# A change to a kernel

A Trainium2 kernel in Tile for eight cores. Each change is traced through the code before it is run; then its result is given, and at the end why.

## The inputs

From the reference program:

~~~python
kernel_name = 'mk_perceiver_d1_seqx_r4_2c4d3d'
~~~

The reference program's inputs, by name, type and shape, before any split over the cores:

~~~text
x: bfloat16 [32, 64, 256]
ctx_1024: bfloat16 [32, 1601, 256]
fside_1x16xSxS2_0: bfloat16 [1, 16, 64, 1601]
L0_xattn_wq: bfloat16 [256, 16, 16]
L0_xattn_bq: bfloat16 [16, 16]
L0_xattn_wk: bfloat16 [256, 16, 16]
L0_xattn_bk: bfloat16 [16, 16]
L0_xattn_wv: bfloat16 [256, 16, 16]
L0_xattn_bv: bfloat16 [16, 16]
L0_xattn_wo: bfloat16 [16, 16, 256]
L0_xattn_bo: bfloat16 [256]
L0_attn_Wq: bfloat16 [256, 2048]
L0_attn_Wk: bfloat16 [256, 256]
L0_attn_Wv: bfloat16 [256, 256]
L0_attn_Wg: bfloat16 [256, 96]
L0_attn_Wo: bfloat16 [2048, 256]
L0_ffn_W_router: bfloat16 [256, 8]
L0_ffn_b_router: bfloat16 [8]
L0_ffn_W1: bfloat16 [8, 256, 1024]
L0_ffn_b1: bfloat16 [8, 1024]
L0_ffn_W2: bfloat16 [8, 1024, 256]
L0_ffn_b2: bfloat16 [8, 256]
~~~

## The kernel

This version passes the check below.

~~~python
import contextlib
import numpy as np
import ml_dtypes
from concourse import bass, mybir
BF = mybir.dt.bfloat16
F32 = mybir.dt.float32
ACT = mybir.ActivationFunctionType
ALU = mybir.AluOpType
AX = mybir.AxisListType
NB = 4
S = 64
D = 256
LK = 1601
NKT = 13
KEYS0 = [k * 128 for k in range(12)] + [LK - 128]
EPS = 1e-5
NRING = 5
FILL = [4000] * 7 + [2800] * 21
def input_shard_spec():
    every = ("core_a", "core_b", "hbm")
    return {"x": (every, None, None), "ctx_1024": (every, None, None)}
def _constants():
    ident = np.eye(128, dtype=np.float32)
    r = np.arange(128)
    qmask = np.stack([((r % 64) // 16 == hh) * 0.25 for hh in range(4)], 1)
    em = np.stack([((r // 16) % 2 == e) * 1.0 for e in range(2)], 1)
    tail = (r >= 128 - (LK - 1536)).astype(np.float32)[:, None]
    key, b = r % 64, r // 64
    q = np.arange(64)
    cm = np.zeros((128, 2, 64), np.float32)
    for bb in range(2):
        cm[:, bb, :] = (b[:, None] == bb) & (q[None, :] >= key[:, None])
    mean = np.stack([(b == bb) / 64.0 for bb in range(2)], 1)
    sel = np.zeros((128, 2, 2, 128), np.float32)
    for bb in range(2):
        for rr in range(2):
            sel[63 + 64 * bb, bb, rr, 64 * rr : 64 * rr + 64] = 1.0
    cols = np.concatenate([qmask, em, tail], 1).astype(np.float32)
    big = np.concatenate(
        [ident, cm.reshape(128, -1), mean, sel.reshape(128, -1)], 1
    ).astype(ml_dtypes.bfloat16)
    return cols, big
def kernel(tc, ins, outs):
    nc = tc.nc
    PE, ACTE, DVE, POOL, SP = nc.tensor, nc.scalar, nc.vector, nc.gpsimd, nc.sync
    out = outs[0]
    x_d = ins["x"].rearrange("b s d -> (b s) d")
    ctx_d = ins["ctx_1024"]
    bias_d = ins["fside_1x16xSxS2_0"].rearrange("o h q k -> (o h q) k")
    cols_np, big_np = _constants()
    cols_d = nc.inline_tensor(cols_np, name="kc_cols")
    big_d = nc.inline_tensor(big_np, name="kc_big")
    with contextlib.ExitStack() as st:
        cp = st.enter_context(tc.sbuf_pool(name="consts", bufs=1))
        wp = st.enter_context(tc.sbuf_pool(name="work", bufs=2))
        lgp = st.enter_context(tc.psum_pool(name="lgp", bufs=2))
        avp = st.enter_context(tc.psum_pool(name="avp", bufs=1))
        pp = st.enter_context(tc.psum_pool(name="pp", bufs=3))
        st.enter_context(tc.manual_schedule(engines={mybir.EngineType.PE, mybir.EngineType.Activation, mybir.EngineType.DVE}))
        def ppt(shape, dt=F32):
            return pp.tile(shape, dt, name="pp_t", tag="pp")
        def wide(shape, dt=F32):
            return lgp.tile(shape, dt, name="lg", tag="lg")
        def wload(name, ap, shape, eng=SP):
            t = cp.tile(shape, BF, name=name)
            eng.dma_start(out=t[:], in_=ap)
            return t
        def w2d(n):
            a = ins[n]
            return a.rearrange("d h k -> d (h k)") if len(a.shape) == 3 else a
        def tpm(n):
            return w2d(n).rearrange("(t p) m -> p t m", p=128)
        ctxT = {}
        def load_ctx(b):
            t = wp.tile([128, 2, NKT * 128], BF, name="ctxT", tag="ctxT")
            SP.dma_start_transpose(out=t[:, :, 0:1536], in_=ctx_d[b, 0:1536, :])
            SP.dma_start_transpose(out=t[:, :, 1536:1664], in_=ctx_d[b, LK - 128 : LK, :])
            ctxT[b] = t
        big = cp.tile([128, big_np.shape[1]], BF, name="big")
        x_sb = cp.tile([128, 2, D], BF, name="x_sb")
        cols = cp.tile([128, cols_np.shape[1]], F32, name="cols")
        eb = cp.tile([128, NKT, 1024], BF, name="eb", tag="eb")
        ACTE.dma_start(out=x_sb[:], in_=x_d.rearrange("(h p) d -> p h d", p=128))
        wk0 = wload("wk0", tpm("L0_xattn_wk"), [128, 2, 256], ACTE)
        ACTE.dma_start(out=big[:, 0:128], in_=big_d[:, 0:128])
        wq0 = wload("wq0", tpm("L0_xattn_wq"), [128, 2, 256], ACTE)
        wv = wload("wv", tpm("L0_xattn_wv"), [128, 2, 256], ACTE)
        ctxT[0] = wp.tile([128, 2, NKT * 128], BF, name="ctxT", tag="ctxT")
        SP.dma_start_transpose(out=ctxT[0][:, :, 0:512], in_=ctx_d[0, 0:512, :])
        ident = big[:, 0:128]
        cmask = big[:, 128:256].rearrange("p (b q) -> p b q", b=2)
        meanc = big[:, 256:258]
        selc = big[:, 258:770].rearrange("p (b r m) -> p b r m", b=2, r=2)
        stage = cp.tile([70, 128], BF, name="stage")
        for i, n in enumerate(("L0_xattn_bk", "L0_xattn_bq")):
            v = ins[n].rearrange("(g c h) k -> c g (h k)", g=2, c=2)
            POOL.dma_start(
                out=stage[64 + 2 * i : 66 + 2 * i, :].rearrange("c (g r) -> c g r", g=2), in_=v
            )
        POOL.dma_start(out=stage[68:70, :], in_=ins["L0_xattn_bv"].rearrange("(a h) k -> a (h k)", a=2))
        POOL.dma_start(out=stage[0:64, :], in_=ins["L0_ffn_b1"].rearrange("e (c p) -> (e c) p", p=128))
        POOL.dma_start(out=cols[:], in_=cols_d[:, :])
        def load_bias(k, n):
            k0 = KEYS0[k]
            SP.dma_start_transpose(out=eb[:, k : k + n, :], in_=bias_d[:, k0 : k0 + 128 * n])
        load_bias(0, 2)
        SP.dma_start_transpose(out=ctxT[0][:, :, 512:1536], in_=ctx_d[0, 512:1536, :])
        SP.dma_start_transpose(out=ctxT[0][:, :, 1536:1664], in_=ctx_d[0, LK - 128 : LK, :])
        load_bias(2, 4)
        load_ctx(1)
        SP.dma_start(out=big[:, 128:], in_=big_d[:, 128:])
        load_bias(6, 6)
        load_bias(12, 1)
        wo = wload("wo", ins["L0_xattn_wo"].rearrange("(a h) k f -> (h k) a f", a=2), [128, 2, 256])
        bo = wload("bo", ins["L0_xattn_bo"].rearrange("(o f) -> o f", o=1), [1, 256])
        load_ctx(2)
        aWk = wload("aWk", tpm("L0_attn_Wk"), [128, 2, 256])
        aWv = wload("aWv", tpm("L0_attn_Wv"), [128, 2, 256])
        aWg = wload("aWg", tpm("L0_attn_Wg"), [128, 2, 96])
        aWq = wload("aWq", tpm("L0_attn_Wq"), [128, 2, 2048])
        aWo = wload("aWo", ins["L0_attn_Wo"].rearrange("(m p) f -> p m f", p=128), [128, 16, 256])
        fWr = wload("fWr", tpm("L0_ffn_W_router"), [128, 2, 8])
        fbr = wload("fbr", ins["L0_ffn_b_router"].rearrange("(o f) -> o f", o=1), [1, 8])
        fb2 = wload("fb2", ins["L0_ffn_b2"][:, :], [8, 256])
        load_ctx(3)
        w1_v = ins["L0_ffn_W1"].rearrange("e (t p) f -> e p t f", p=128)
        w2_v = ins["L0_ffn_W2"].rearrange("e (c p) f -> e p c f", p=128)
        Wt = {}
        def load_expert(key, e):
            w1 = wp.tile([128, 2, 1024], BF, name="W1", tag="W1", bufs=NRING)
            w2 = wp.tile([128, 8, 256], BF, name="W2", tag="W2", bufs=NRING)
            SP.dma_start(out=w1[:], in_=w1_v[e])
            SP.dma_start(out=w2[:], in_=w2_v[e])
            Wt[key] = (w1, w2)
        for e in range(NRING):
            load_expert((0, e), e)
        ones = cp.tile([128, 128], BF, name="ones")
        DVE.memset(ones[:], 1.0)
        epsc = cp.tile([128, 2], F32, name="epsc")
        DVE.memset(epsc[:, 0:1], EPS)
        DVE.memset(epsc[:, 1:2], -0.5)
        wk = cp.tile([128, 2, 2, 128], BF, name="wk")
        wq = cp.tile([128, 2, 2, 128], BF, name="wq")
        for dst, src in ((wk, wk0), (wq, wq0)):
            for t in range(2):
                DVE.tensor_copy(
                    dst[:, t].rearrange("p c (g r) -> p c g r", g=2),
                    src[:, t].rearrange("p (g c r) -> p c g r", g=2, c=2))
        bcol = cp.tile([128, 70], F32, name="bcol")
        b1c = lambda e, c: bcol[:, e * 8 + c : e * 8 + c + 1]
        bkc = lambda c: bcol[:, 64 + c : 65 + c]
        bqc = lambda c: bcol[:, 66 + c : 67 + c]
        bvc = lambda c: bcol[:, 68 + c : 69 + c]
        tailm = cols[:, 6:7]
        def layernorm(xt, name):
            stt = wp.tile([128, 6], F32, name=name + "s", tag="ln_s")
            mv = wp.tile([128, 2], F32, name=name + "m", tag="ln_m")
            DVE.bn_stats(stt[:], xt)
            DVE.bn_aggr(mv[:], stt[:])
            ln = wp.tile([128, 2], F32, name=name + "l", tag="ln_l")
            POOL.tensor_tensor(ln[:, 0:1], mv[:, 1:2], epsc[:, 0:1], ALU.add)
            POOL.tensor_tensor(ln[:, 1:2], ln[:, 0:1], epsc[:, 1:2], ALU.pow)
            return mv[:, 0:1], ln[:, 1:2]
        def to_T(xn, name):
            tp = ppt([128, 2, 128], BF)
            for t in range(2):
                PE.transpose(tp[:, t, :], xn[:, 128 * t : 128 * t + 128], ident)
            r = wp.tile([128, 2, 128], BF, name=name, tag="xnT")
            DVE.tensor_copy(r[:], tp[:])
            return r
        def constants():
            stp = ppt([128, 70], BF)
            PE.transpose(stp[:], stage[:], ident[0:70, 0:70])
            DVE.tensor_copy(bcol[:], stp[:])
        Qb = cp.tile([128, 2, 4, 4, 64], BF, name="Qb")
        def queries(h):
            mean, rstd = layernorm(x_sb[:, h, :], "ln1")
            xn = wp.tile([128, D], BF, name="xn1", tag="xn")
            DVE.tensor_scalar(xn[:], x_sb[:, h, :], mean, rstd, ALU.subtract, ALU.mult)
            xnT = to_T(xn, "xn1T")
            if h == 0:
                constants()
            for c in range(2):
                qp = ppt([128, 128])
                for t in range(2):
                    PE.matmul(qp[:], lhsT=wq[:, t, c], rhs=xnT[:, t, :], start=t == 0, stop=t == 1)
                for hh in range(4):
                    DVE.tensor_scalar(
                        Qb[:, c, 2 * h : 2 * h + 2, hh, :],
                        qp[:].rearrange("p (b q) -> p b q", b=2),
                        bqc(c), cols[:, hh : hh + 1], ALU.add, ALU.mult,
                    )
        def exp_bias(k):
            ACTE.activation(eb[:, k, :], eb[:, k, :], ACT.Exp)
            if k == NKT - 1:
                DVE.tensor_scalar(eb[:, k, :], eb[:, k, :], tailm, None, ALU.mult)
        ctxo = cp.tile([128, 2, 2, NB, 64], BF, name="ctxo")
        KTs, Vs, projected = {}, {}, {}
        def project(b):
            cT = ctxT[b]
            KT = wp.tile([128, 2, NKT * 128], BF, name="KT", tag="KT", bufs=3)
            V = wp.tile([128, NKT, 256], BF, name="V", tag="V", bufs=3)
            KTs[b], Vs[b] = KT, V
            projected[b] = 0
            for n0 in range(0, NKT * 128, 512):
                n = min(512, NKT * 128 - n0)
                for c in range(2):
                    kp = ppt([128, 512])
                    for t in range(2):
                        PE.matmul(
                            kp[:, :n], lhsT=wk[:, t, c], rhs=cT[:, t, n0 : n0 + n],
                            start=t == 0, stop=t == 1,
                        )
                    DVE.tensor_scalar(KT[:, c, n0 : n0 + n], kp[:, :n], bkc(c), None, ALU.add)
                    yield 2 * n
                for k in range(n0 // 128, (n0 + n) // 128, 2):
                    m = min(2, NKT - k)
                    vp = ppt([128, 2, 256])
                    for j in range(m):
                        for t in range(2):
                            PE.matmul(
                                vp[:, j, :], lhsT=cT[:, t, (k + j) * 128 : (k + j + 1) * 128],
                                rhs=wv[:, t, :], start=t == 0, stop=t == 1,
                            )
                    if b and (k // 2) % 2:
                        ACTE.activation(V[:, k : k + m, :], vp[:, :m, :], ACT.Copy)
                    else:
                        DVE.tensor_copy(V[:, k : k + m, :], vp[:, :m, :])
                    projected[b] = k + m
                    yield 512 * m
        def logits(b, k):
            KT = KTs[b]
            lg = wide([128, 2, 512])
            for c in range(2):
                for g in range(2):
                    PE.matmul(
                        lg[:, g, 256 * c : 256 * c + 256],
                        lhsT=KT[64 * g : 64 * g + 64, c, k * 128 : k * 128 + 128],
                        rhs=Qb[64 * g : 64 * g + 64, c, b, :, :],
                        start=True, stop=True,
                    )
            E_t = wp.tile([128, 1024], BF, name="E_t", tag="E", bufs=4)
            ACTE.activation(E_t[:], lg[:].rearrange("p a n -> p (a n)"), ACT.Exp)
            return E_t
        def biased(b, k, E_t):
            eng = POOL if k % 4 == 0 and k < NKT - 1 else DVE
            eng.tensor_tensor(E_t[:], E_t[:], eb[:, k, :], ALU.mult)
        avs = {}
        def weighted(b, k, E_t):
            V = Vs[b]
            P_t = E_t[:].rearrange("p (a i n) -> p a i n", a=2, i=4)
            if k == 0:
                avs[b] = avp.tile([128, 2, 2, 2, 64], F32, name="av", tag="av")
            av = avs[b]
            for a in range(2):
                for i in range(4):
                    PE.matmul(
                        av[32 * i : 32 * i + 32, 0, a],
                        lhsT=V[:, k, (4 * a + i) * 32 : (4 * a + i) * 32 + 32],
                        rhs=P_t[:, a, i, :],
                        start=(k == 0 and a == 0), stop=k == NKT - 1, skip_group_check=True,
                    )
            for i in range(4):
                PE.matmul(
                    av[32 * i : 32 * i + 32, 1],
                    lhsT=ones[:, 0:32], rhs=P_t[:, :, i, :],
                    start=False, stop=k == NKT - 1, skip_group_check=True,
                )
            if k < NKT - 1:
                return
            sel = []
            for j in (1, 0):
                u = wp.tile([128, 2, 64], F32, name="u", tag=f"u{j}", bufs=1)
                DVE.tensor_scalar(u[:], av[:, j, :, 1, :], cols[:, 5:6], None, ALU.mult)
                DVE.scalar_tensor_tensor(u[:], av[:, j, :, 0, :], cols[:, 4:5], u[:], ALU.mult, ALU.add)
                sel.append(u)
            den, num = sel
            DVE.reciprocal(den[:], den[:])
            DVE.tensor_tensor(num[:], num[:], den[:], ALU.mult)
            for a in range(2):
                DVE.tensor_scalar(num[:, a], num[:, a], bvc(a), None, ALU.add)
            DVE.tensor_copy(ctxo[:, 0, :, b, :], num[:])
            DVE.tensor_tensor(ctxo[:, 1, :, b, :], num[:], ctxo[:, 0, :, b, :], ALU.subtract)
        x1 = cp.tile([128, 2, D], F32, name="x1")
        x2 = cp.tile([128, 2, D], F32, name="x2")
        def attn(h, big_psum):
            alloc = wide if big_psum else ppt
            U = 2 if big_psum else 1
            op = ppt([128, 256])
            for a in range(2):
                for j in range(2):
                    PE.matmul(
                        op[:], lhsT=ctxo[:, j, a, 2 * h : 2 * h + 2, :].rearrange("p b q -> p (b q)"),
                        rhs=wo[:, a, :], start=a == 0 and j == 0, stop=False,
                    )
            PE.matmul(op[:], lhsT=ones[0:1, :], rhs=bo[:], start=False, stop=True)
            DVE.tensor_tensor(x1[:, h, :], op[:], x_sb[:, h, :], ALU.add)
            mean, rstd = layernorm(x1[:, h, :], "ln2")
            xn = wp.tile([128, D], BF, name="xn2", tag="xn")
            DVE.tensor_scalar(xn[:], x1[:, h, :], mean, rstd, ALU.subtract, ALU.mult)
            yield 1280
            xT = to_T(xn, "xn2T")
            yield 256
            kp = ppt([128, 4, 128])
            for v in range(4):
                for t in range(2):
                    for r in range(2):
                        PE.matmul(kp[64 * r : 64 * r + 64, v, :], lhsT=aWk[:, t, 64 * v : 64 * v + 64],
                                  rhs=xT[:, t, :], start=t == 0, stop=t == 1)
            kT = wp.tile([128, 4, 128], BF, name="akT", tag="akT")
            DVE.tensor_copy(kT[:], kp[:])
            yield 1024
            vp = ppt([128, 512])
            for t in range(2):
                PE.matmul(vp[:, 0:256], lhsT=xT[:, t, :], rhs=aWv[:, t, :], start=t == 0, stop=t == 1)
            for t in range(2):
                PE.matmul(vp[:, 256:352], lhsT=xT[:, t, :], rhs=aWg[:, t, :], start=t == 0, stop=t == 1)
            Vx = wp.tile([128, 4, 65], BF, name="aVx", tag="aVx")
            DVE.memset(Vx[:, :, 64:65], 1.0)
            DVE.tensor_copy(Vx[:, :, 0:64], vp[:, 0:256].rearrange("p (v d) -> p v d", v=4))
            ez = wp.tile([128, 96], F32, name="ez", tag="ez")
            ACTE.activation(ez[:], vp[:, 256:352], ACT.Exp, scale=-1.0)
            DVE.tensor_scalar(ez[:], ez[:], 1.0, None, ALU.add)
            gt = wp.tile([128, 96], F32, name="gt", tag="gt")
            DVE.reciprocal(gt[:], ez[:])
            g3 = gt[:].rearrange("p (h j) -> p h j", j=3)
            gs = wp.tile([128, 32], F32, name="gs", tag="gs")
            DVE.tensor_tensor(gs[:], g3[:, :, 1], g3[:, :, 2], ALU.add)
            gc = wp.tile([128, 16, 2], BF, name="gc", tag="gc")
            DVE.tensor_copy(gc[:].rearrange("p m r -> p (m r)"), g3[:, :, 0])
            yield 700
            qT = wp.tile([128, 16, 128], BF, name="aqT", tag="aqT", bufs=1)
            for m0 in range(0, 16, 4 * U):
                qp = alloc([128, 4 * U, 128])
                for i in range(4 * U):
                    for t in range(2):
                        PE.matmul(qp[:, i, :], lhsT=aWq[:, t, 128 * (m0 + i) : 128 * (m0 + i) + 128],
                                  rhs=xT[:, t, :], start=t == 0, stop=t == 1)
                for j in range(U):
                    s_ = slice(m0 + 4 * j, m0 + 4 * j + 4)
                    if (m0 // 4 + j) % 2:
                        ACTE.activation(qT[:, s_, :], qp[:, 4 * j : 4 * j + 4], ACT.Copy, scale=0.125)
                    else:
                        DVE.tensor_scalar(qT[:, s_, :], qp[:, 4 * j : 4 * j + 4], 0.125, None, ALU.mult)
                yield 1024 * U
            pT = wp.tile([128, 4, 8, 2, 64], BF, name="apT", tag="apT", bufs=1)
            def scores(sc, c, r):
                for v in (2 * c, 2 * c + 1):
                    for b in range(2):
                        PE.matmul(
                            sc[64 * b : 64 * b + 64, 256 * (v % 2) : 256 * (v % 2) + 256],
                            lhsT=kT[64 * r : 64 * r + 64, v, 64 * b : 64 * b + 64],
                            rhs=qT[64 * r : 64 * r + 64, 4 * v : 4 * v + 4, 64 * b : 64 * b + 64],
                            start=True, stop=True,
                        )
            for c in range(2):
                for r0 in range(0, 2, U):
                    sc = alloc([128, U, 512])
                    for r in range(U):
                        scores(sc[:, r], c, r0 + r)
                    es = wp.tile([128, 8 * U, 64], BF, name="es", tag="es", bufs=1)
                    ACTE.activation(es[:].rearrange("p i q -> p (i q)"),
                                    sc[:].rearrange("p u n -> p (u n)"), ACT.Exp)
                    for b in range(2):
                        DVE.tensor_tensor(
                            pT[:, 2 * c + r0 : 2 * c + r0 + U, :, b, :],
                            es[:].rearrange("p (u i) q -> p u i q", u=U),
                            cmask[:, b, :].unsqueeze(1).unsqueeze(1).to_broadcast([128, U, 8, 64]),
                            ALU.mult)
                    yield 600 * U
            on = wp.tile([128, 32, 64], BF, name="aon", tag="aon", bufs=1)
            n0 = 0
            while n0 < 32:
                ap = alloc([128, U, 512])
                m_all = min(7 * U, 32 - n0)
                for j in range(m_all):
                    v, i, r = (n0 + j) // 8, (n0 + j) % 8 // 2, (n0 + j) % 2
                    PE.matmul(
                        ap[:, j // 7, 65 * (j % 7) : 65 * (j % 7) + 65],
                        lhsT=pT[:, v // 2 * 2 + r, 4 * (v % 2) + i].rearrange("p b q -> p (b q)"),
                        rhs=Vx[:, v, :], start=True, stop=True)
                for u in range(U):
                    m = min(7, 32 - n0 - 7 * u)
                    if m <= 0:
                        continue
                    av_ = ap[:, u, 0 : 65 * m].rearrange("p (j d) -> p j d", d=65)
                    f = wp.tile([128, 7], F32, name="af", tag="af")
                    DVE.reciprocal(f[:, :m], av_[:, :, 64])
                    DVE.tensor_tensor(f[:, :m], f[:, :m], gs[:, n0 + 7 * u : n0 + 7 * u + m], ALU.mult)
                    DVE.tensor_tensor(
                        on[:, n0 + 7 * u : n0 + 7 * u + m, :], av_[:, :, 0:64],
                        f[:, :m].unsqueeze(2).to_broadcast([128, m, 64]), ALU.mult)
                n0 += 7 * U
                yield 460 * U
            cp_ = ppt([128, 64])
            vmp = cp_[:, 0:8].rearrange("p (v b) -> p v b", v=4)
            for v in range(4):
                for r in range(2):
                    PE.matmul(vmp[64 * r : 64 * r + 64, v, :], lhsT=Vx[:, v, 0:64], rhs=meanc,
                              start=True, stop=True)
            gcp = cp_[:, 16:48].rearrange("p (b m) -> p b m", b=2)
            for b in range(2):
                for r in range(2):
                    PE.matmul(gcp[:, b], lhsT=selc[:, b, r, :], rhs=gc[:, :, r],
                              start=r == 0, stop=r == 1)
            vm = wp.tile([128, 4, 2], F32, name="vm", tag="vm")
            DVE.tensor_copy(vm[:], vmp)
            cv = wp.tile([128, 16, 2], F32, name="cv", tag="cv")
            for b in range(2):
                DVE.tensor_tensor(cv[:, :, b].rearrange("p (v i) -> p v i", v=4),
                                  gcp[:, b].rearrange("p (v i) -> p v i", v=4),
                                  vm[:, :, b : b + 1].to_broadcast([128, 4, 4]), ALU.mult)
            yield 600
            oT = wp.tile([128, 16, 128], BF, name="aoT", tag="aoT", bufs=1)
            for n0 in (0, 8):
                tp = alloc([128, 8, 128], BF)
                for j in range(8):
                    n = 2 * (n0 + j)
                    PE.transpose(tp[:, j, :], on[:, n : n + 2, :].rearrange("p a d -> p (a d)"), ident)
                if n0:
                    ACTE.activation(oT[:, n0 : n0 + 8, :], tp[:, 0:8], ACT.Copy)
                else:
                    DVE.tensor_copy(oT[:, n0 : n0 + 8, :], tp[:, 0:8])
                oe = oT[:, n0 : n0 + 8, :].rearrange("p n (b q) -> p n b q", b=2)[:, :, :, 63]
                DVE.tensor_tensor(oe, oe, cv[:, n0 : n0 + 8, :], ALU.add)
                yield 1024
            op = ppt([128, 256])
            for n0 in (0, 8):
                for n in range(n0, n0 + 8):
                    PE.matmul(op[:], lhsT=oT[:, n, :], rhs=aWo[:, n, :],
                              start=n == 0, stop=n == 15)
                yield 2048
            DVE.tensor_tensor(x2[:, h, :], op[:], x1[:, h, :], ALU.add)
        fin = cp.tile([128, 2, D], BF, name="fin")
        def ffn(h, big_psum, experts):
            alloc = wide if big_psum else ppt
            U = 2 if big_psum else 1
            mean, rstd = layernorm(x2[:, h, :], "ln3")
            xn = wp.tile([128, D], F32, name="xn3", tag="xn3", bufs=1)
            DVE.tensor_scalar(xn[:], x2[:, h, :], mean, rstd, ALU.subtract, ALU.mult)
            xh = wp.tile([128, D], BF, name="xn3h", tag="xn")
            DVE.tensor_copy(xh[:], xn[:])
            xl = wp.tile([128, D], BF, name="xn3l", tag="xnl", bufs=1)
            DVE.tensor_tensor(xl[:], xn[:], xh[:], ALU.subtract)
            yield 0
            xT = to_T(xh, "xn3T")
            xTl = to_T(xl, "xn3Tl")
            yield 512
            rp = ppt([128, 8])
            for j, xx in enumerate((xT, xTl)):
                for t in range(2):
                    PE.matmul(rp[:], lhsT=xx[:, t, :], rhs=fWr[:, t, :], start=t == 0 and j == 0, stop=False)
            PE.matmul(rp[:], lhsT=ones[0:1, :], rhs=fbr[:], start=False, stop=True)
            lgt = wp.tile([128, 8], F32, name="lgt", tag="lgt")
            DVE.tensor_copy(lgt[:], rp[:])
            top = wp.tile([128, 8], F32, name="top", tag="top")
            DVE.max(top[:], lgt[:])
            dl = wp.tile([128, 8], F32, name="dl", tag="dl")
            DVE.tensor_scalar(dl[:], lgt[:], top[:, 0:1], None, ALU.subtract)
            ex = wp.tile([128, 8], F32, name="ex", tag="ex")
            ACTE.activation(ex[:], dl[:], ACT.Exp)
            wm = wp.tile([128, 8], F32, name="wm", tag="wm")
            ws = wp.tile([128, 1], F32, name="ws", tag="ws")
            DVE.scalar_tensor_tensor(wm[:], lgt[:], top[:, 1:2], ex[:], ALU.is_ge, ALU.mult,
                                     accum_out=ws[:])
            wr = wp.tile([128, 1], F32, name="wr", tag="wr")
            DVE.reciprocal(wr[:], ws[:])
            DVE.tensor_scalar(wm[:], wm[:], wr[:], None, ALU.mult)
            wb = wp.tile([128, 8], BF, name="wb", tag="wb")
            DVE.tensor_copy(wb[:], wm[:])
            state = {"acc": x2[:, h, :]}
            def accumulate(yp, scal, last):
                if last:
                    dst = fin[:, h, :]
                else:
                    t = wp.tile([128, D], F32, name="acc", tag="acc")
                    dst = t[:]
                if scal is None:
                    DVE.tensor_tensor(dst, yp[:], state["acc"], ALU.add)
                else:
                    DVE.scalar_tensor_tensor(dst, yp[:], scal, state["acc"], ALU.mult, ALU.add)
                state["acc"] = dst
            def second(e, hT, last):
                w2 = Wt[(h, e)][1]
                yp = ppt([128, 256])
                for c in range(8):
                    PE.matmul(yp[:], lhsT=hT[:, c, :], rhs=w2[:, c, :], start=c == 0, stop=c == 7)
                accumulate(yp, wm[:, e : e + 1], last)
            prev = None
            for n, e in enumerate(experts):
                w1 = Wt[(h, e)][0]
                hT = wp.tile([128, 8, 128], BF, name="hT", tag="hT")
                for c0 in range(0, 8, 4 * U):
                    hp = alloc([128, 4 * U, 128])
                    for c in range(4 * U):
                        for t in range(2):
                            PE.matmul(
                                hp[:, c, :], lhsT=w1[:, t, (c0 + c) * 128 : (c0 + c + 1) * 128],
                                rhs=xT[:, t, :], start=t == 0, stop=t == 1)
                    for c in range(4 * U):
                        if (c0 + c) // 4:
                            ACTE.activation(hT[:, c0 + c, :], hp[:, c, :], ACT.Relu, bias=b1c(e, c0 + c))
                        else:
                            DVE.tensor_scalar(hT[:, c0 + c, :], hp[:, c, :], b1c(e, c0 + c), 0.0,
                                              ALU.add, ALU.max)
                    yield 1024 * U
                if n == 1:
                    wtp = ppt([8, 128], BF)
                    PE.transpose(wtp[:], wb[:], ident)
                    wT = wp.tile([8, 128], BF, name="wT", tag="wT")
                    DVE.tensor_copy(wT[:], wtp[:])
                if n == 2:
                    b2p = ppt([128, 256])
                    PE.matmul(b2p[:], lhsT=wT[:], rhs=fb2[:], start=True, stop=True)
                    accumulate(b2p, None, False)
                if prev is not None:
                    second(*prev, False)
                    yield 2048
                prev = (e, hT)
                nxt = NEXT_LOAD.get((h, n))
                if nxt is not None:
                    load_expert(*nxt)
            second(*prev, True)
            yield 2048
        def drain(g):
            for _ in g:
                pass
        def pull(g, cols_):
            got = 0
            while g is not None and got < cols_:
                n = next(g, None)
                if n is None:
                    return False
                got += n
            return True
        def constants():
            stp = ppt([128, 70], BF)
            PE.transpose(stp[:], stage[:], ident[0:70, 0:70])
            DVE.tensor_copy(bcol[:], stp[:])
        NEXT_LOAD = {}
        for n in range(8):
            nx = n + NRING - 1
            if n >= 1 and nx < 8:
                NEXT_LOAD[(0, n)] = ((0, nx), nx)
        order1 = [(i + 8 - NRING) % 8 for i in range(8)]
        def chain(*gs):
            for g in gs:
                yield from g()
        bulk = chain(lambda: project(0), lambda: project(1), lambda: project(2), lambda: project(3))
        bulk2 = ffn(0, False, list(range(8)))
        primary = None
        live = {"bulk": True, "primary": False, "bulk2": False}
        def fill(cols_, chunks=1):
            got = 0
            while got < cols_:
                n = None
                if chunks and live["primary"]:
                    n = next(primary, None)
                    chunks -= 1
                    if n is None:
                        live["primary"] = False
                        live["bulk2"] = True
                        continue
                elif live["bulk"]:
                    n = next(bulk, None)
                    if n is None:
                        live["bulk"] = False
                        continue
                elif live["bulk2"]:
                    n = next(bulk2, None)
                    if n is None:
                        live["bulk2"] = False
                        continue
                else:
                    return
                got += n
        steps = []
        for b in range(NB):
            for k0 in range(0, NKT, 2):
                steps.append((b, list(range(k0, min(NKT, k0 + 2)))))
        queries(0)
        for k in range(2):
            exp_bias(k)
        pend = []
        for s_, (b, ks) in enumerate(steps):
            while projected.get(b, 0) <= ks[-1]:
                next(bulk)
            if s_ == 2:
                queries(1)
            Es = [(b, k, logits(b, k)) for k in ks]
            if b == 0:
                for k in ks:
                    if k + 2 < NKT:
                        exp_bias(k + 2)
            for p in pend:
                weighted(*p)
            if s_ == 14:
                primary = attn(0, False)
                live["primary"] = True
            pend = Es
            share = FILL[s_] // (len(Es) + 1)
            for p in Es:
                fill(share)
                biased(*p)
            fill(share)
        for p in pend:
            weighted(*p)
        while live["primary"]:
            fill(1)
        for e in range(8):
            Wt[(1, e)] = Wt.get((0, e))
        primary = attn(1, True)
        live["primary"] = True
        while live["primary"]:
            fill(2000)
        while live["bulk2"]:
            fill(2000)
        for e in range(8):
            Wt[(1, e)] = Wt[(0, e)]
        for n in range(8 - NRING):
            NEXT_LOAD[(1, n + 1)] = ((1, n), n)
        drain(ffn(1, True, order1))
        every = cp.tile([128, 8, 2 * D], BF, name="every", tag="eb")
        with tc.collective(replica_groups=[list(range(8))], shared_outs=[every[:]], sems=1) as cc:
            (recv,) = cc.sems
            inc = cc.remote_dma_broadcast_einops(
                every[:], fin[:].rearrange("p h d -> p (h d)"), remote_sem=recv, repeat="R p f -> S p R f")
            cc.wait_inc(recv, inc, acquire=[every[:]])
        out_v = out.rearrange("b s d -> (b s) d").rearrange("(r h p) d -> p r h d", r=8, h=2)
        for h in range(2):
            SP.dma_start(out=out_v[:, :, h, :], in_=every[:].rearrange("p r (h d) -> p r h d", h=2)[:, :, h, :])
~~~

## The check

Each version is built for the chip and then run in the instruction-level simulator with its race detector on. The run must end, and the outputs must be finite and agree with the reference within bounds. A version can fail by a data race, a semaphore race, a deadlock, NaN or inf, wrong values, a read of memory that it has not written, or a refusal by the build. The simulator fills memory that was never written with NaN and refuses most reads of bytes that still belong to an earlier tile. Tile gives a tile its slot at its first write; tiles of one tag take their slots in the order in which the code first writes them, while other ready work may be reordered; a deadlock over slots is found when the kernel is built.

## Change 1, to the kernel above

~~~diff
--- before.py
+++ after.py
@@ -15,7 +15,7 @@
 KEYS0 = [k * 128 for k in range(12)] + [LK - 128]
 EPS = 1e-5
 NRING = 5
-FILL = [4000] * 7 + [2800] * 21
+FILL = [3900] * 7 + [2500] * 21
 def input_shard_spec():
     every = ("core_a", "core_b", "hbm")
     return {"x": (every, None, None), "ctx_1024": (every, None, None)}
@@ -80,11 +80,14 @@
         x_sb = cp.tile([128, 2, D], BF, name="x_sb")
         cols = cp.tile([128, cols_np.shape[1]], F32, name="cols")
         eb = cp.tile([128, NKT, 1024], BF, name="eb", tag="eb")
-        ACTE.dma_start(out=x_sb[:], in_=x_d.rearrange("(h p) d -> p h d", p=128))
-        wk0 = wload("wk0", tpm("L0_xattn_wk"), [128, 2, 256], ACTE)
-        ACTE.dma_start(out=big[:, 0:128], in_=big_d[:, 0:128])
-        wq0 = wload("wq0", tpm("L0_xattn_wq"), [128, 2, 256], ACTE)
+        SP.dma_start(out=x_sb[:, 0], in_=x_d[0:128, :])
+        SP.dma_start(out=big[:, 0:128], in_=big_d[:, 0:128])
+        w0 = wp.tile([128, 8, 256], BF, name="w0", tag="aon", bufs=1)
+        wk0, wq0 = w0[:, 0:2], w0[:, 2:4]
+        ACTE.dma_start(out=wk0, in_=tpm("L0_xattn_wk"))
+        ACTE.dma_start(out=wq0, in_=tpm("L0_xattn_wq"))
         wv = wload("wv", tpm("L0_xattn_wv"), [128, 2, 256], ACTE)
+        ACTE.dma_start(out=x_sb[:, 1], in_=x_d[128:256, :])
         ctxT[0] = wp.tile([128, 2, NKT * 128], BF, name="ctxT", tag="ctxT")
         SP.dma_start_transpose(out=ctxT[0][:, :, 0:512], in_=ctx_d[0, 0:512, :])
         ident = big[:, 0:128]
@@ -92,13 +95,13 @@
         meanc = big[:, 256:258]
         selc = big[:, 258:770].rearrange("p (b r m) -> p b r m", b=2, r=2)
         stage = cp.tile([70, 128], BF, name="stage")
+        POOL.dma_start(out=stage[0:64, :], in_=ins["L0_ffn_b1"].rearrange("e (c p) -> (e c) p", p=128))
         for i, n in enumerate(("L0_xattn_bk", "L0_xattn_bq")):
             v = ins[n].rearrange("(g c h) k -> c g (h k)", g=2, c=2)
             POOL.dma_start(
                 out=stage[64 + 2 * i : 66 + 2 * i, :].rearrange("c (g r) -> c g r", g=2), in_=v
             )
         POOL.dma_start(out=stage[68:70, :], in_=ins["L0_xattn_bv"].rearrange("(a h) k -> a (h k)", a=2))
-        POOL.dma_start(out=stage[0:64, :], in_=ins["L0_ffn_b1"].rearrange("e (c p) -> (e c) p", p=128))
         POOL.dma_start(out=cols[:], in_=cols_d[:, :])
         def load_bias(k, n):
             k0 = KEYS0[k]
@@ -141,7 +144,7 @@
         DVE.memset(epsc[:, 1:2], -0.5)
         wk = cp.tile([128, 2, 2, 128], BF, name="wk")
         wq = cp.tile([128, 2, 2, 128], BF, name="wq")
-        for dst, src in ((wk, wk0), (wq, wq0)):
+        def permute(dst, src):
             for t in range(2):
                 DVE.tensor_copy(
                     dst[:, t].rearrange("p c (g r) -> p c g r", g=2),
@@ -173,13 +176,13 @@
             PE.transpose(stp[:], stage[:], ident[0:70, 0:70])
             DVE.tensor_copy(bcol[:], stp[:])
         Qb = cp.tile([128, 2, 4, 4, 64], BF, name="Qb")
-        def queries(h):
+        def normed(h):
             mean, rstd = layernorm(x_sb[:, h, :], "ln1")
             xn = wp.tile([128, D], BF, name="xn1", tag="xn")
             DVE.tensor_scalar(xn[:], x_sb[:, h, :], mean, rstd, ALU.subtract, ALU.mult)
+            return xn
+        def queries(h, xn):
             xnT = to_T(xn, "xn1T")
-            if h == 0:
-                constants()
             for c in range(2):
                 qp = ppt([128, 128])
                 for t in range(2):
@@ -239,7 +242,7 @@
                         rhs=Qb[64 * g : 64 * g + 64, c, b, :, :],
                         start=True, stop=True,
                     )
-            E_t = wp.tile([128, 1024], BF, name="E_t", tag="E", bufs=4)
+            E_t = wp.tile([128, 1024], BF, name="E_t", tag="E", bufs=6)
             ACTE.activation(E_t[:], lg[:].rearrange("p a n -> p (a n)"), ACT.Exp)
             return E_t
         def biased(b, k, E_t):
@@ -299,6 +302,8 @@
             xn = wp.tile([128, D], BF, name="xn2", tag="xn")
             DVE.tensor_scalar(xn[:], x1[:, h, :], mean, rstd, ALU.subtract, ALU.mult)
             yield 1280
+            for _ in range(2):
+                yield -1 if h == 0 else 0
             xT = to_T(xn, "xn2T")
             yield 256
             kp = ppt([128, 4, 128])
@@ -442,7 +447,9 @@
             DVE.tensor_copy(xh[:], xn[:])
             xl = wp.tile([128, D], BF, name="xn3l", tag="xnl", bufs=1)
             DVE.tensor_tensor(xl[:], xn[:], xh[:], ALU.subtract)
-            yield 0
+            if h == 0:
+                for _ in range(4):
+                    yield -1
             xT = to_T(xh, "xn3T")
             xTl = to_T(xl, "xn3Tl")
             yield 512
@@ -573,46 +580,62 @@
                         continue
                 else:
                     return
+                if n < 0:
+                    return
                 got += n
         steps = []
         for b in range(NB):
             for k0 in range(0, NKT, 2):
                 steps.append((b, list(range(k0, min(NKT, k0 + 2)))))
-        queries(0)
+        permute(wk, wk0)
+        xn = normed(0)
+        constants()
         for k in range(2):
             exp_bias(k)
-        pend = []
+        permute(wq, wq0)
+        for _ in range(2):
+            next(bulk)
+        queries(0, xn)
+        xn = normed(1)
+        pend = [[], []]
         for s_, (b, ks) in enumerate(steps):
             while projected.get(b, 0) <= ks[-1]:
                 next(bulk)
             if s_ == 2:
-                queries(1)
+                queries(1, xn)
             Es = [(b, k, logits(b, k)) for k in ks]
             if b == 0:
                 for k in ks:
                     if k + 2 < NKT:
                         exp_bias(k + 2)
-            for p in pend:
+            for p in pend[1]:
                 weighted(*p)
-            if s_ == 14:
+            if s_ == 16:
                 primary = attn(0, False)
                 live["primary"] = True
-            pend = Es
-            share = FILL[s_] // (len(Es) + 1)
-            for p in Es:
+            share = FILL[s_] // 3
+            for i in range(3):
                 fill(share)
-                biased(*p)
-            fill(share)
-        for p in pend:
+                if i < len(pend[0]):
+                    biased(*pend[0][i])
+            pend = [Es, pend[0]]
+        for p in pend[1]:
+            weighted(*p)
+        fill(1000)
+        for p in pend[0]:
+            biased(*p)
+        fill(1000)
+        for p in pend[0]:
             weighted(*p)
         while live["primary"]:
             fill(1)
+        fill(4500)
         for e in range(8):
             Wt[(1, e)] = Wt.get((0, e))
         primary = attn(1, True)
         live["primary"] = True
         while live["primary"]:
-            fill(2000)
+            fill(1800)
         while live["bulk2"]:
             fill(2000)
         for e in range(8):
~~~

### Trace

1. The diff, in order.
 - FILL: 4000/2800 become 3900/2500.
 - x_sb is loaded in two halves on SP and ACT. `wk0`/`wq0` become views of `w0`, tag "aon", bufs=1. The order of the `stage` loads changes.
 - `permute` becomes a function. `queries` is split into `normed` and `queries`, and `constants()` is called separately.
 - Tag "E" goes from 4 to 6 buffers.
 - attn and ffn yield -1 for h == 0, and `fill` returns on a negative.
 - The step loop delays `biased` by one step and `weighted` by two. Every step makes three fills of `FILL[s_] // 3`. attn(0) starts at step 16, and the tail is rearranged.

2. Tag "aon". `w0` is 8*256*2 = 4096 bytes, and `on` is 32*64*2 = 4096. The two ACT DMAs write w0[:, 0:4], and only that part is read, by the two `permute` calls before the loop. `on` is first written in attn(0) at step 16 or later. No unwritten read, and the slot is free by then.

3. Preamble. `permute(wk, wk0)`, `normed(0)` and `constants()` (which fills `bcol`) precede the two `next(bulk)`, which read `wk`, `bkc` and ctxT[0][:, :, 0:512]. `permute(wq, wq0)` precedes `queries(0, xn)`. All 70 rows of `stage` are still loaded. The second `xn` of `normed(1)` waits until step 2; tag "xn" has two slots, and its next user is attn at step 16. This closes.

4. Space, in bytes per partition, padded to 32. Constants: big 1568, x_sb 1024, cols 32, eb 26624, wv 1024, stage 256, wo 1024, bo 512, aWk/aWv/aWg 2432, aWq and aWo 16384, fWr/fbr/fb2 576, ones 256, epsc 32, wk/wq 2048, bcol 288, Qb 4096, ctxo 2048, x1/x2 4096, fin 1024; total 65344. Work: ctxT 13312, W1/W2 40960, KT/V 39936, E 12288, xn/xnT 2048, ln 192, u 1024, akT 2048, aVx 1088, ez/gt 1536, gs/gc 384, aqT 4096, apT 8192, es 2048, aon 4096, af/vm/cv 384, aoT 4096, xn3/xnl 1536, acc 2048, hT 4096, router smalls 512, wT 512; total 146432. The sum is 211776. The Trainium skill's SBUF page gives about 208 KiB usable, 212992. It fits by about 1,200.

5. Tag "E". At step s the code writes E_s before `weighted` reads E_{s-2}. E_s, E_{s-1} and E_{s-2} hold at most 2+2+2 = 6 tiles. Six slots suffice; the seventh tile is written only after the oldest pair's matmuls appear in the code.

6. ctxo and av. Step 13 makes (b=1, k=12). It is biased at step 14 and weighted at step 15. attn(0) starts at 16, after ctxo for b=0,1 is written. The single av slot passes from b=1 (last read at step 15) to b=2 (first write at step 16). This closes.

7. The -1 yields. `while live["primary"]: fill(1)` calls again after each early return, and attn and ffn each yield a finite number, so the Python loops end. `fill(4500)` may return early at a -1, which only shifts work.

8. Tags "KT" and "V" keep bufs=3, so project(3) takes the slots of project(0). The last reader of KT[0] is `logits(0, 12)` at step 6. The last reader of V[0] is `weighted(0, 12)`. In the passing code that ran at the start of step 7; now it runs at the start of step 8. Does any fill emit project(3)'s V write earlier?

9. Count the yields of `bulk`. One project has three blocks of [1024, 1024, 1024, 1024] and then [256, 256, 512], which is 15 items. Project(3) starts at item 46. Items 46 and 47 write KT[3], and item 48 writes V[3][:, 0:2].
 - Before the loop: items 1-2. Step 0's `while projected...` takes item 3. Each fill has share 3900//3 = 1300.
 - Step 0: 4-5, 6-7, 8-9.
 - Step 1: 10-11; 12-14 (1024+256 = 1280 < 1300, so one more); 15-16 (512+1024).
 - Step 2: 17-22. Step 3: 23-24, 25-26, 27-29.
 - Step 4: 30-31, 32-33, 34-35. Step 5: 36-41.
 - Step 6, now with three fills although ks = [12]: 42-44 (1024+256+256); 45-46 (512+1024); 47-48.
 Item 48 is therefore emitted in step 6.

10. The same count for the passing code, share 1333, gives 41 after step 5. Its step 6 had one tile, so `share = 4000 // 2 = 2000` and two fills: 42-45 (2048) and 46-47. It stopped at 47, and step 7 emitted `weighted(0, 12)` before item 48. The third fill in a one-tile step is what puts item 48 in step 6.

11. Follow item 48. Its copy has b=3, k=0, so `(k // 2) % 2` is 0 and the line is `DVE.tensor_copy(V[:, k : k + m, :], vp[:, :m, :])`. As the first write of V[3] it needs a slot. V[0], V[1] and V[2] hold all three, and V[0] is the earliest to be free. V[0] is free only after the matmuls of `weighted(0, 12)` at step 8.

12. Those matmuls read E_t of (0, 12) after `biased(0, 12)`, which is emitted in step 7 through `pend[0]`. With k = 12, `eng = POOL if k % 4 == 0 and k < NKT - 1 else DVE` picks DVE. `tc.manual_schedule(engines={... PE, Activation, DVE})` names DVE, so its instructions are read as keeping code order. The multiply thus stands behind the step 6 copy. The cycle is: V[3] copy on DVE, waiting for V[0]'s release, waiting for `weighted(0, 12)` on PE, waiting for `biased(0, 12)` on DVE, behind the V[3] copy.

13. Could another slot free earlier? V[1] and V[2] are read by `weighted` for b=1 and b=2, later still. Could timing break the cycle? No: the item counts are fixed Python arithmetic, so it stands on every schedule that keeps DVE's order.

14. Weighing: space, aon, E, av and ctxo close. The V slot cycle of steps 8 to 13 is certain if DVE keeps code order, and it is met when the build assigns slots. The forecast is a deadlock over tag "V" found at build.

Verdict before the run: it deadlocks (chance of passing: 5 in 100).

### Result

The version deadlocked.

~~~text
concourse.bass_interp.DeadlockException: Deadlock detected!
Tile every_2883 (needed by I-2885, InstRemoteDMABroadcastHostgenTriggerAnt from kernel.py::647) is waiting for a slot of tag 'eb' of pool 'consts' (bufs=1); all of that tag's slots are held by eb_114.
Tile W1_1980 (needed by I-1982, InstDMACopy from kernel.py::135) is waiting for a slot of tag 'W1' (without tag= or offset=, a tile's tag is its name) of pool 'work' (bufs=5); all of that tag's slots are held by W1_167, W1_171, W1_175, W1_179, W1_183.
Tile W2_1981 (needed by I-1983, InstDMACopy from kernel.py::136) is waiting for a slot of tag 'W2' (without tag= or offset=, a tile's tag is its name) of pool 'work' (bufs=5); all of that tag's slots are held by W2_168, W2_172, W2_176, W2_180, W2_184.
Tile V_723 (needed by I-738, InstTensorCopy from kernel.py::231) is waiting for a slot of tag 'V' (without tag= or offset=, a tile's tag is its name) of pool 'work' (bufs=3); all of that tag's slots are held by V_219, V_355, V_573.
Tile pp_t_788 (needed by I-789, InstMatmult from kernel.py::213) is waiting for a slot of tag 'pp' of pool 'pp' (bufs=3); all of that tag's slots are held by pp_t_733, pp_t_777, pp_t_784.
If the tiles on a line above must be live at the same time, raise bufs= for their tag or give some of them another tag.
Core 0, ins I-783, InstTensorTensor from kernel.py::250 deadlocked waiting for instruction I-738, InstTensorCopy from kernel.py::231 to start in instruction I-783
Core 0, ins I-787, InstTensorScalarPtr from kernel.py::217 deadlocked waiting for instruction I-783, InstTensorTensor from kernel.py::250 to start in instruction I-787
Core 0, ins I-790, InstMatmult from kernel.py::213 deadlocked waiting for instruction I-789, InstMatmult from kernel.py::213 to start in instruction I-790
Core 0, ins I-791, InstTensorScalarPtr from kernel.py::217 deadlocked waiting for instruction I-790, InstMatmult from kernel.py::213 to complete in instruction I-791
[cut]
~~~

## Trying a fix

Steps 9 to 12 found it. `V_723` is item 48's V[3]; `V_219`, `V_355`, `V_573` hold all three slots. The biased multiply `I-783` is behind its copy `I-738`. A repair can hold item 48 until `weighted(0, 12)` is emitted; a fourth V, 6656 bytes, exceeds the about 1,200 left.

~~~diff
--- before.py
+++ after.py
@@ -219,4 +219,6 @@
                 for k in range(n0 // 128, (n0 + n) // 128, 2):
                     m = min(2, NKT - k)
+                    while len(Vs) > 3:
+                        yield -1
                     vp = ppt([128, 2, 256])
                     for j in range(m):
@@ -272,4 +274,5 @@
             if k < NKT - 1:
                 return
+            del Vs[b]
             sel = []
             for j in (1, 0):
~~~

`Vs` holds four entries once project(3) starts, so `fill` returns at -1 after item 47 until step 8 emits `weighted(0, 12)` and deletes V[0]. Items 48 to 60 then fit in steps 8 to 12, before attn at 16, and no forced `next(bulk)` meets the guard. No space is added. The hidden risk is tag "xnT": ffn(0) starts at step 24 and emits its transposes and router matmuls in one fill of step 25, before attn(1), so that closes too. Chance of passing: 85 in 100.

The patched version passed the check.

The run bears out the V cycle and shows the guard suffices with `bufs=3` and every fill target kept; the patched version was not run on a chip. It cures the fault: item 48 follows the last matmuls on V[0]. Counted with the share 2500 // 3 = 833, items 48 to 60 end in step 11, not in step 12. It gives up filler: one fill of step 6 stops after item 47, and step 7 gets no `bulk` items. Lower shares for steps 6 and 7 could be another place to mend; they were not tried.

## Why change 1 failed

The rule comes from the code, and the message confirms it: DVE keeps code order, and a tile of tag "V" takes one of three slots at its first write. So nothing that must run before the oldest V is free may stand behind the next V's first write on DVE, or on any in-order engine behind an instruction that waits for that write. The matmuls of `weighted(0, 12)` run on PE, so their coming later in the code is not in itself a cycle; the DVE multiply that they need, `biased(0, 12)`, must not come after the copy.

`fill` restarts at `got = 0`, so each call's overshoot is free extra work. Before the change, step 6 made only two fills and stopped at item 47, and step 7 emitted the last `weighted` of b=0 before its fills. The change did two things that meet here: the third fill put item 48 in step 6, and the delay of `biased` by one step put `biased(0, 12)` in step 7, behind it.

On a chip. The build stops while the instructions are being ordered, so no program exists and nothing reaches a chip.

On a chip. The build stops while the instructions are being ordered, so no program exists and nothing reaches a chip.

The trace in hindsight. The forecast was right. Steps 9 to 12 decided it, and their counts hold, as does the byte sum of step 4. Step 12 rested on a reading, "read as keeping code order"; the message, in which one DVE instruction waits for another to start, settles it. The closures of aon, E and av in steps 2, 5 and 6 are consistent with the patched version, which keeps those lines and passed. No second fault was shown.

To carry over. When a change delays the consumers of a pooled tile and alters how much filler work is emitted per step, count in code order where the next tile of that tag is first written, overshoot of each fill included, and check that no instruction needed to free the oldest slot stands behind that write on the same in-order engine, or behind an instruction on another in-order engine that waits for that write.
